# A change to a kernel

A Trainium2 kernel in raw Bass. Each change is traced through the code before it is run; then its result is given, and at the end why.

## The inputs

From the reference program:

~~~python
kernel_name = 'mk_macaron_d1_jaxref_r8_f661d2'
_drawn_inputs = setup_inputs
def setup_inputs(seed: int=0):
    np.random.seed(seed)
    _w = jnp.asarray
    def _L0_attn_setup():
        import jax, jax.numpy as jnp
        import numpy as np
        W_SEG = 256
        R = 4
        H = 16
        key = jax.random.key(seed)
        k0, k1, k2 = jax.random.split(key, 3)
        B, S, Hid = (2, 1024, 128)
        X = jax.random.normal(k0, (B, S, Hid), dtype=jnp.float32)
        Wq = jax.random.normal(k1, (Hid, Hid), dtype=jnp.float32) * 0.02
        bq = jnp.zeros((Hid,), jnp.float32)
        Wkv = jax.random.normal(k2, (Hid, 2 * Hid), dtype=jnp.float32) * 0.02
        bkv = jnp.zeros((2 * Hid,), jnp.float32)
        return {'X': X, 'Wq': Wq, 'bq': bq, 'Wkv': Wkv, 'bkv': bkv}
    _L0_attn_in = _L0_attn_setup()
    def _L0_ffn_setup():
        import jax, jax.numpy as jnp
        import numpy as np
        B, S, D, H, E = (4, 256, 128, 512, 8)
        key = jax.random.key(seed)
        ks = jax.random.split(key, 8)
        s_d = 1.0 / np.sqrt(D)
        s_h = 1.0 / np.sqrt(H)
        return {'x': jax.random.normal(ks[0], (B, S, D), dtype=jnp.float32), 'gate_w': jax.random.uniform(ks[1], (E, D), jnp.float32, -s_d, s_d), 'gate_b': jax.random.uniform(ks[2], (E,), jnp.float32, -s_d, s_d), 'w1': jax.random.uniform(ks[3], (E, H, D), jnp.float32, -s_d, s_d), 'b1': jax.random.uniform(ks[4], (E, H), jnp.float32, -s_d, s_d), 'w2': jax.random.uniform(ks[5], (E, D, H), jnp.float32, -s_h, s_h), 'b2': jax.random.uniform(ks[6], (E, D), jnp.float32, -s_h, s_h)}
    _L0_ffn_in = _L0_ffn_setup()
    _d = {'L0_attn_X': _L0_attn_in['X'], 'L0_attn_Wq': _L0_attn_in['Wq'], 'L0_attn_bq': _L0_attn_in['bq'], 'L0_attn_Wkv': _L0_attn_in['Wkv'], 'L0_attn_bkv': _L0_attn_in['bkv'], 'L0_ffn_gate_w': _L0_ffn_in['gate_w'], 'L0_ffn_gate_b': _L0_ffn_in['gate_b'], 'L0_ffn_w1': _L0_ffn_in['w1'], 'L0_ffn_b1': _L0_ffn_in['b1'], 'L0_ffn_w2': _L0_ffn_in['w2'], 'L0_ffn_b2': _L0_ffn_in['b2']}
    _x0 = _d['L0_attn_X']
    _d['L0_attn_X'] = jax.random.normal(jax.random.fold_in(jax.random.key(seed), 1), (32, 256, 128), dtype=_x0.dtype)
    del _x0
    return _d
def setup_inputs(seed=0):
    import zlib
    import numpy as np
    out = dict(_drawn_inputs(seed))
    spreads = {'L0_attn_bq': (0.0, 0.8), 'L0_attn_bkv': (0.0, 0.1)}
    factors = {'L0_attn_Wq': 8.0, 'L0_attn_Wkv': 2.919}
    for name, (base, spread) in spreads.items():
        noise = np.random.default_rng([zlib.crc32(name.encode()), seed]).standard_normal(out[name].shape)
        drawn = base * np.exp(spread * noise) if base else spread * noise
        out[name] = jnp.asarray(drawn.astype(out[name].dtype))
    for name, factor in factors.items():
        out[name] = (out[name] * factor).astype(out[name].dtype)
    return out
~~~

## The kernel

This version passes the check below. Parts that the changes do not touch are left out, as marked.

~~~python
from contextlib import ExitStack
import numpy as np
import concourse.bass as bass
from concourse import mybir
ALU = mybir.AluOpType
ACT = mybir.ActivationFunctionType
AX = mybir.AxisListType
ENGINE = mybir.EngineType
F32 = mybir.dt.float32
BF16 = mybir.dt.bfloat16
I32 = mybir.dt.int32
U32 = mybir.dt.uint32
P = 128
HEADS, HEAD_DIM, R = 16, 8, 4
CLASS_HEADS = HEADS // R
CLASS_CH = CLASS_HEADS * HEAD_DIM
ROWS = CLASS_HEADS // 2
PAIR = 2 * (HEAD_DIM + 1)
TOKENS_MAX = 8192
REGION = TOKENS_MAX // P + 1
SLOTS_MAX = 40
C_IDENT, C_TRI, C_IOTA, C_LOWER, C_HEAD, C_SLOT, C_REGION, C_EXPERT, C_END = (
# ... lines 23 to 36 left out
def macaron_kernel(nc, x, w_qkv, b_qkv, gate_w, gate_b, w1, b1, w2, b2, consts, out):
    TOKENS, D = x.shape
    E = gate_w.shape[1]
    HID = w1.shape[2]
    HC = HID // P
    CHUNKS = TOKENS // (P * R)
    TILES = TOKENS // P
    groups = {(0, 0): (0, 2), (0, 1): (2, 3), (0, 2): (5, 3), (0, 3): (8, 4), (0, 4): (12, 4),
              (1, 0): (0, 4), (1, 1): (4, 4), (1, 2): (8, 4), (1, 3): (12, 4)}
    phases = list(groups)
    phase_no = {k: i for i, k in enumerate(phases)}
    LAST = {0: 4, 1: 3}
# ... lines 49 to 53 left out
    for f in range(2):
        at = 0
        for g in range(1, LAST[f] + 1):
# ... lines 57 to 59 left out
            at = end
# ... lines 61 to 64 left out
    C_MEAN, C_RSTD, C_TOKEN = D, D + 1, D + 7
    STATS = 6
# ... lines 67 to 70 left out
    WEIGHT_SLOTS = 6
# ... lines 72 to 74 left out
    HIDDEN = 3
    SEQ = P // 2
    EPS = 1e-5
    SCALE = float(1.0 / np.sqrt(HEAD_DIM))
    QKV = 3 * CLASS_CH
    QKVG = QKV + E
    TG_MAX = max(chunks for _, chunks in groups.values()) * R
    sorted_rows = nc.dram_tensor("sorted_rows", ((1 + E * REGION) * P, W), F32, kind="Internal").ap()
    sorted_tiles = sorted_rows.rearrange("(n p) w -> n p w", p=P)
# ... lines 84 to 97 stand in the diff
    stream_no = {step: n for n, step in enumerate(stream)}
    def stream_bank(n):
        return n % 2 if stream[n][0] == "ffn0" else 0
    UNDER_WAY = 3
    pool_order = []
    for f in range(2):
        early = [("rows", (f, g), t) for g in range(LAST[f]) for t in range(groups[f, g][1] * R)]
        final = [("rows", (f, LAST[f]), t) for t in range(groups[f, LAST[f]][1] * R)]
        outs = [("out", f, i) for i in range(WORK)]
        ahead = (0, 14)[f]
        pool_order += early + outs[:ahead] + final + outs[ahead:]
    pool_no = {item: q for q, item in enumerate(pool_order)}
    def tiles_ahead_of(q):
# ... lines 111 to 120 stand in the diff
    DEVIATIONS_TILE = 68
    def number(f, i):
        return f * WORK + i
# ... lines 124 to 135 left out
    with ExitStack() as ctx:
        def sb(name, shape, dt=F32):
            return ctx.enter_context(nc.sbuf_tensor(name, shape, dt))
        def sem(name):
            return ctx.enter_context(nc.semaphore(name))
        bank = [ctx.enter_context(nc.psum_tensor(f"bank{i}", [P, 512], F32)) for i in range(2)]
        classes = ctx.enter_context(nc.psum_tensor("classes", [P, R, 512], F32))
        bank += [classes[:, r, :] for r in range(R)]
        bank += [ctx.enter_context(nc.psum_tensor(f"bank{i}", [P, 512], F32)) for i in range(6, 8)]
        cst = sb("cst", [P, C_END])
        ident = cst[:, C_IDENT:C_IDENT + P]
        expert_iota = cst[:, C_IOTA:C_IOTA + E]
        lower = cst[:, C_LOWER:C_LOWER + (E + 1) * E].rearrange("p (i e) -> p i e", e=E)
        head_mask = cst[:, C_HEAD:C_HEAD + CLASS_HEADS]
        slot_iota = cst[:, C_SLOT:C_SLOT + SLOTS_MAX]
        region_row = cst[:, C_REGION:C_REGION + E]
        expert_no = cst[:, C_EXPERT:C_EXPERT + 2 * E]
        tri = sb("tri", [P, P], BF16)
# ... lines 154 to 160 stand in the diff
        gate_b_sb = sb("gate_b_sb", [P, E])
        wqkv_sb = sb("wqkv_sb", [P, R, QKV])
        bqkv_sb = sb("bqkv_sb", [P, R, QKV])
# ... lines 164 to 174 left out
        stats_sb = sb("stats_sb", [P, CHUNKS * R, STATS])
        stats = {"ffn0": stats_sb[:], "attn": x_sb[:, :, D:D + STATS], "ffn1": stats_sb[:]}
        rstd_a = sb("rstd_a", [P, CHUNKS * R])
        mean = x_sb[:, :, C_MEAN]
        rstd = {"attn": rstd_a[:], "ffn0": x_sb[:, :, C_RSTD], "ffn1": x_sb[:, :, C_RSTD]}
        diff = sb("diff", [P, TN_MAX])
# ... lines 181 to 190 stand in the diff
        att_T = sb("att_T", [P, P])
        logits = sb("logits", [P, TG_MAX, E])
        top = sb("top", [P, TG_MAX])
# ... lines 194 to 204 left out
        before = sb("before", [P, 2 * E + 1])
# ... lines 206 to 232 left out
        inv_sum = sb("inv_sum", [P, R * CLASS_HEADS])
        attended = sb("attended", [P, 2, R * CLASS_HEADS, HEAD_DIM])
        consts_loaded, weights_loaded = sem("consts_loaded"), sem("weights_loaded")
# ... lines 236 to 242 stand in the diff
        qk_bias_loaded, k_bias_ready = sem("qk_bias_loaded"), sem("k_bias_ready")
        att_T_done, att_T_copied = sem("att_T_done"), sem("att_T_copied")
        numbered = sem("numbered")
# ... lines 246 to 254 stand in the diff
        routed, tabled = sem("routed"), sem("tabled")
        landed = [sem(f"landed{s}") for s in range(UNDER_WAY)]
        pads_stored = sem("pads_stored")
        rows_loaded = [sem(f"rows_loaded{q}") for q in range(QUADS)]
        w_staged = sem("w_staged")
        x_staged, xT_done, xT_copied = sem("x_staged"), sem("xT_done"), sem("xT_copied")
        h_done, relu_done = sem("h_done"), sem("relu_done")
        y_done, residual_ready, y_ready = sem("y_done"), sem("residual_ready"), sem("y_ready")
        y_summed = sem("y_summed")
        qkv_done, qkv_scaled, v_ready = sem("qkv_done"), sem("qkv_scaled"), sem("v_ready")
        qkT_done, q_ready, k_ready = sem("qkT_done"), sem("q_ready"), sem("k_ready")
        scores_done, shifted, exp_done = sem("scores_done"), sem("shifted"), sem("exp_done")
        probsT_done, probsT_copied = sem("probsT_done"), sem("probsT_copied")
        ctx_done, ctx_used, x2_ready = sem("ctx_done"), sem("ctx_used"), sem("x2_ready")
        block = ctx.enter_context(nc.Block())
        qkT = bank[2][:, 256:256 + 2 * P]
# ... lines 271 to 284 stand in the diff
        def load4(eng, which, table, i, top):
            _, values = nc.values_load_multi_w_load_instructions(
                table[0:1, i:i + QUAD], engines=(which,), min_val=0, max_val=top,
                skip_runtime_bounds_check_because="list_tiles makes them, within the tables for any routing")
            return values
        @block.sync
        def _(sp):
            def load_chunk(c):
                sp.dma_start(x_sb[:, c * R:(c + 1) * R, 0:D], x_chunks[:, c]).then_inc(x_loaded[c], 16)
# ... lines 294 to 315 left out
            def load_rows(f, i, n):
# ... lines 317 to 319 left out
                at = load4(sp, ENGINE.SP, tile_of[f], i, E * REGION)
# ... lines 321 to 325 left out
            def store_pads(f):
                sp.wait_ge(tabled, list_no[f, LAST[f]] + 1)
                for i in range(0, E, QUAD):
                    at = load4(sp, ENGINE.SP, pad_row[f], i, (1 + (E - 1) * REGION) * P + TOKENS)
                    for j in range(QUAD):
                        sp.dma_start(sorted_rows[bass.ds(at[j], P), :], filler[:]).then_inc(pads_stored, 16)
            for f in range(2):
                for g in range(1, LAST[f] + 1):
# ... lines 334 to 336 left out
                    wait_landed(sp, pool_no["rows", (f, g), groups[f, g][1] * R - 1])
# ... lines 338 to 345 left out
                if f == 0:
                    for lo, hi, tiles in ((0, WHOLE, SETTLED), (WHOLE, CHUNKS, WORK)):
                        wait_landed(sp, pool_no["out", 0, tiles - 1])
                        for c in range(lo, hi):
                            sp.dma_start(x_sb[:, c * R:(c + 1) * R, 0:OUT_W],
                                         x1_chunks[:, c]).then_inc(x_loaded[c], 16)
            wait_landed(sp, pool_no["out", 1, WORK - 1])
        @block.gpsimd
# ... lines 354 to 360 stand in the diff
            nc.gpsimd.memset(filler[:, 0:C_TOKEN], 0.0).then_inc(fillers_made, 1)
            nc.gpsimd.iota(filler_no, [[0, 1]], base=NOBODY, channel_multiplier=0).then_inc(fillers_made, 1)
            nc.gpsimd.memset(gate_by_class[:], 0.0).then_inc(blocks_cleared, 1)
            nc.gpsimd.memset(v_pairs[:], 0.0).then_inc(blocks_cleared, 1)
            pool.wait_ge(blocks_cleared, 2)
            for h in range(2):
                s = slice(h * SEQ, (h + 1) * SEQ)
                at = h * (HEAD_DIM + 1) + HEAD_DIM
# ... lines 369 to 373 left out
            def add_attended(c):
                pool.wait_ge(ctx_used, c + 1)
                chunk = x_sb[:, c * R:(c + 1) * R, :]
                theirs = bass.AP(chunk.tensor, chunk.offset,
# ... lines 378 to 436 stand in the diff
                if item[0] == "rows":
                    _, k, t = item
                    if t == 0:
                        pool.wait_ge(routed, phase_no[k] + 1)
                    if q >= UNDER_WAY:
                        pool.wait_ge(landed[q % UNDER_WAY], 16 * (q // UNDER_WAY))
                    pool.indirect_dma_start(
                        out=sorted_rows, out_offset=bass.IndirectOffsetOnAxis(ap=rows[k][:, t:t + 1], axis=0),
                        in_=x_sb[:, groups[k][0] * R + t, :], in_offset=None).then_inc(landed[q % UNDER_WAY], 16)
                else:
                    _, f, i = item
# ... lines 448 to 450 left out
                    pool.indirect_dma_start(
                        out=(x1, out)[f], out_offset=bass.IndirectOffsetOnAxis(ap=tile_no[:, s, :], axis=0),
                        in_=y_rows[:, s, 0:(OUT_W, D)[f]], in_offset=None, bounds_check=TOKENS - 1,
                        oob_is_err=False).then_inc(landed[q % UNDER_WAY], 16)
        @block.scalar
        def _(act):
# ... lines 457 to 470 stand in the diff
                nc.scalar.activation(xc_T[:, n % 2, :, :], bank[stream_bank(n)][:, :], ACT.Copy).then_inc(xc_copied, 1)
            def experts(f):
                def relu(i):
                    n = number(f, i)
                    act.wait_ge(h_done, n + 1)
                    for c in range(HC):
                        last = nc.scalar.activation(hT[:, n % HIDDEN, c, :], bank[n % HIDDEN][:, c * P:(c + 1) * P],
                                                    ACT.Relu,
                                                    bias=stage_w[:, n % WEIGHT_SLOTS, HID + c:HID + c + 1])
                    last.then_inc(relu_done, 1)
# ... lines 481 to 495 left out
                for i in range(WORK):
# ... lines 497 to 499 left out
                    if (f, i) == (0, DEVIATIONS_TILE + 1):
                        deviation(("attn", 0))
            def attention_step(j):
                if 0 <= j + 2 < CHUNKS:
                    n = j + 2
# ... lines 505 to 514 stand in the diff
                                             .rearrange("p (s n) -> p s n", s=3), ACT.Copy,
                                             scale=rstd_a[:, i:i + 1])
                    nc.scalar.activation(raw_x1[:, n * R:(n + 1) * R, :],
                                         bank[1][:, 0:R * QKVG].rearrange("p (r n) -> p r n", r=R)[:, :, QKV:QKVG],
                                         ACT.Copy).then_inc(qkv_scaled, 1)
                if j + 3 < CHUNKS:
                    copy_chunk("attn", j + 3)
# ... lines 522 to 526 left out
                if 0 <= j + 2 < CHUNKS:
# ... lines 528 to 530 left out
                    nc.scalar.activation(q_T[:], qkT[:, 0:P], ACT.Identity, bias=qk_bias[:, 0:1]).then_inc(q_ready, 1)
                    for h in range(CLASS_HEADS):
# ... lines 533 to 545 stand in the diff
                    if c == min(at + chunks - (at == 0), CHUNKS - 1):
                        deviation(("ffn0", at))
# ... lines 548 to 550 left out
            copy_chunk("attn", 0)
# ... lines 552 to 556 left out
        def _(dve):
            count = [0]
            def done(ins):
                count[0] += 1
                return ins.then_inc(v_done, 1)
            def own():
                dve.wait_ge(v_done, count[0])
# ... lines 564 to 566 left out
            def centre_gate():
                dve.wait_ge(gate_mean_done, 1)
                nc.vector.tensor_tensor(gate_c[:], gate_sb[:], bank[4][:, 0:E], ALU.subtract).then_inc(gate_centred, 1)
                done(nc.vector.tensor_copy(gate_mean[:], bank[4][:, 0:E]))
            def centre_qkv():
                dve.wait_ge(qkv_means_done, 1)
                dve.wait_ge(gate_centred, 1)
                nc.vector.tensor_tensor(wqkv_c[:, :, 0:QKV], wqkv_sb[:],
                                        bank[5][:, 0:R * QKV].rearrange("p (r n) -> p r n", r=R),
                                        ALU.subtract).then_inc(centred, 1)
                nc.vector.tensor_copy(wqkv_c[:, :, QKV:QKVG],
                                      gate_c[:].unsqueeze(1).to_broadcast([P, R, E])).then_inc(centred, 1)
            def gate_for_attention():
# ... lines 580 to 582 left out
                for r in range(R):
                    s = slice(r * CLASS_CH, (r + 1) * CLASS_CH)
                    nc.vector.tensor_tensor(gate_by_class[s, r, :], gate_rows[s, :], gate_mean[s, :],
                                            ALU.subtract).then_inc(gate_ready, 1)
            def bias_by_head():
                dve.wait_ge(qk_bias_loaded, 16 * R * 2)
                nc.vector.tensor_scalar(k_bias[:], head_mask, qk_bias[:, 1:2], None, ALU.mult).then_inc(k_bias_ready, 1)
# ... lines 590 to 592 left out
            def variance(step):
                use, at = step
                n = norms[step] * R
                t = slice(at * R, at * R + n)
                own()
                some = stats[use][:, t]
                me, mo = some[:, :, 1], some[:, :, 4]
                done(nc.vector.tensor_tensor(diff[:, 0:n], me, mo, ALU.subtract))
                done(nc.vector.tensor_tensor(m2[:, 0:n], some[:, :, 2], some[:, :, 5], ALU.add))
                own()
                done(nc.vector.scalar_tensor_tensor(out=square[:, 0:n], in0=diff[:, 0:n], scalar=0.25,
                                                    in1=diff[:, 0:n], op0=ALU.mult, op1=ALU.mult))
                if use != "attn":
                    done(nc.vector.scalar_tensor_tensor(out=mean[:, t], in0=diff[:, 0:n], scalar=0.5, in1=mo,
# ... lines 607 to 621 stand in the diff
                return ap.unsqueeze(2).to_broadcast([P, ap.shape[1], w])
            def logits_of(k):
                n = groups[k][1] * R
                return logits_bank(k)[:, 0:n * E].rearrange("p (t e) -> p t e", e=E)
# ... lines 626 to 633 stand in the diff
                dve.sem_inc(logits_taken, 1)
            def pick(k):
                at, chunks = groups[k]
# ... lines 637 to 656 stand in the diff
                done(nc.vector.tensor_tensor(hit[:, some], logits[:, some], per_token(top[:, some]), ALU.is_ge))
                yield
                own()
                done(nc.vector.tensor_tensor(hit[:, some], hit[:, some], per_expert(expert_iota, n), ALU.mult))
                yield
                own()
                done(nc.vector.tensor_reduce(first[:, some], hit[:, some], AX.X, ALU.min))
                yield
                own()
                if phase_no[k]:
                    dve.wait_ge(ranks_done, phase_no[k])
                nc.vector.tensor_tensor(onehot[:, some], per_expert(expert_iota, n), per_token(first[:, some]),
                                        ALU.is_equal).then_inc(onehot_ready, 1)
                yield
            def place_rows(k):
# ... lines 672 to 674 left out
                dve.wait_ge(ranks_done, phase_no[k] + 1)
# ... lines 676 to 687 left out
                nc.vector.tensor_copy(rows[k][:], rows_f[:, t]).then_inc(routed, 1)
                yield
            def list_tiles(k):
# ... lines 691 to 763 left out
            def some(steps, n):
# ... lines 765 to 769 left out
            def experts(f, chores):
# ... lines 771 to 803 left out
                def take_moments(i):
                    n, s = number(f, i), ring(f, i)
                    dve.wait_ge(y_summed, n + 1)
                    nc.vector.bn_stats(y_rows[:, s, D:OUT_W], y_rows[:, s, 0:D]).then_inc(y_ready, 1)
# ... lines 808 to 828 left out
            def attention_step(j):
                if 0 <= j - 1 < CHUNKS:
# ... lines 831 to 836 left out
                    got = bank[6][:, 0:R * ROWS * PAIR].rearrange("p (w d) -> p w d", d=HEAD_DIM + 1)
                    done(nc.vector.reciprocal(inv_sum[:], got[:, :, HEAD_DIM]))
                    own()
                    nc.vector.tensor_tensor(mine, got[:, :, 0:HEAD_DIM],
                                            inv_sum[:].unsqueeze(2).to_broadcast([P, R * CLASS_HEADS, HEAD_DIM]),
                                            ALU.mult).then_inc(ctx_used, 1)
# ... lines 843 to 848 stand in the diff
                for g in range(LAST[1]):
# ... lines 850 to 858 stand in the diff
                    m = row_max[:, 8 * s:8 * s + 8].rearrange("p (r h) -> p r h", r=2)
                    done(nc.vector.tensor_reduce(m, sc, AX.X, ALU.max))
                    own()
                    nc.vector.tensor_tensor(
                        probs[:, n % 2, 2 * s:2 * s + 2, :].rearrange("p r (h q) -> p r h q", q=SEQ), sc,
                        m.unsqueeze(3).to_broadcast([P, 2, CLASS_HEADS, SEQ]), ALU.subtract).then_inc(shifted, 1)
# ... lines 865 to 868 left out
                if 0 <= j + 2 < CHUNKS:
                    n = j + 2
                    dve.wait_ge(qkv_scaled, n + 1)
                    for b in range(2):
                        s = slice(b * SEQ, (b + 1) * SEQ)
                        for h in range(2):
# ... lines 875 to 877 left out
                            last = nc.vector.tensor_tensor(
                                v_pairs[h * SEQ:(h + 1) * SEQ, n % V_SLOTS, :, :, b, col:col + HEAD_DIM],
                                pair(qkv[:, 2, :, :]), pair(bqkv_sb[:, :, 2 * CLASS_CH:]), ALU.add)
                    last.then_inc(v_ready, 1)
                if 0 <= j - 1 < CHUNKS:
                    dve.wait_ge(att_T_done, j)
                    nc.vector.tensor_copy(att_T[:], bank[0][:, 0:P]).then_inc(att_T_copied, 1)
                if placing:
                    whole(placing)
            def first_moments(lo, hi):
                for c in range(lo, hi):
                    dve.wait_ge(x_loaded[c], 16)
                    moments("ffn0", c)
            dve.wait_ge(numbered, 2)
            first_moments(0, 1)
            centre_gate()
# ... lines 894 to 945 stand in the diff
            bias_by_head()
            dve.wait_ge(blocks_cleared, 2 + 2 * V_SLOTS)
            for j in STEPS:
# ... lines 949 to 965 stand in the diff
        def _(pe):
            def transpose_chunk(use, c):
                n = stream_no[use, c]
                pe.wait_ge(x_loaded[c], 16 if use == "ffn0" else 32)
                depth = 2 if use == "ffn0" else 1
# ... lines 971 to 974 left out
                for r in range(R):
                    last = nc.tensor.transpose(bank[stream_bank(n)][:, r * P:(r + 1) * P], x_sb[:, c * R + r, 0:D],
                                               ident)
                last.then_inc(xc_done, 1)
            def gate(c):
# ... lines 980 to 982 left out
                for r in range(R):
                    t = (c - groups[k][0]) * R + r
                    last = nc.tensor.matmul(logits_bank(k)[:, t * E:(t + 1) * E], xc_T[:, n % 2, r, :], gate_c[:],
                                            start=True, stop=True)
                last.then_inc(logits_done, 1)
            def gate_attended(c):
                k = next(k for k in phases if k[0] == 1 and groups[k][0] <= c < sum(groups[k]))
                at = (c - groups[k][0]) * R * E
# ... lines 991 to 996 left out
            def rank(k):
                n = groups[k][1] * R
                at = ranks_of(k)
                pe.wait_ge(onehot_ready, phase_no[k] + 1)
                for t in range(n):
                    later = at[:, (t + 1) * E:(n + 1) * E].rearrange("p (t e) -> p t e", e=E)
                    last = nc.tensor.matmul(later, ones[:], onehot[:, t:t + 1, :].to_broadcast([P, n - t, E]),
                                            start=(t == 0), stop=(t == n - 1), skip_group_check=True)
                    if t == 0:
                        nc.tensor.matmul(at[:, 0:n * E], tri[:], onehot[:, 0:n].rearrange("p t e -> p (t e)"),
                                         start=False, stop=False, skip_group_check=True)
                last.then_inc(ranks_done, 1)
            def experts(f, chores):
# ... lines 1010 to 1015 left out
                def hidden(i):
# ... lines 1017 to 1022 left out
                    for c in range(HC):
                        last = nc.tensor.matmul(bank[n % HIDDEN][:, c * P:(c + 1) * P],
# ... lines 1025 to 1027 left out
                def output(i):
# ... lines 1029 to 1032 left out
                    for c in range(HC):
                        last = nc.tensor.matmul(bank[4 + n % 2][:, 0:D], hT[:, n % HIDDEN, c, :],
                                                w2_sb[:, bass.ds(expert[i], 1), c, :], start=(c == 0), stop=(c == HC - 1))
                    last.then_inc(y_done, 1)
# ... lines 1037 to 1057 left out
            def attention_step(j):
                if 0 <= j + 2 < CHUNKS:
# ... lines 1060 to 1064 left out
                    for r in range(R):
                        last = nc.tensor.matmul(bank[1][:, r * QKVG:(r + 1) * QKVG], xc_T[:, m % 2, r, :],
                                                wqkv_c[:, r, :], start=True, stop=True)
                    last.then_inc(qkv_done, 1)
                if j + 3 < CHUNKS:
                    transpose_chunk("attn", j + 3)
# ... lines 1071 to 1079 stand in the diff
                    pe.wait_ge(k_ready, n + 1)
                    if n >= 1:
# ... lines 1082 to 1087 stand in the diff
                            s = slice(b * SEQ, (b + 1) * SEQ)
                            last = nc.tensor.matmul(classes[s, r, 0:CLASS_HEADS * SEQ], q_T[rows_r, s],
                                                    k_by_head[rows_r, :, s], start=True, stop=True)
                    last.then_inc(scores_done, 1)
                if 0 <= j < CHUNKS:
                    if j >= 1:
                        pe.wait_ge(ctx_used, j)
                    for s in range(2):
                        pe.wait_ge(exp_done, 2 * j + s + 1)
                        for u in range(4):
                            r, w = 2 * s + u // 2, u % 2
                            last = nc.tensor.transpose(bank[6 + s][:, u * P:(u + 1) * P],
                                                       probs[:, j % 2, r, w * P:(w + 1) * P], ident)
                        last.then_inc(probsT_done, 1)
                if 0 <= j - 1 < CHUNKS:
                    c = j - 1
                    pe.wait_ge(ctx_used, c + 1)
                    pe.wait_ge(xc_copied, CHUNKS + min(CHUNKS, j + 4))
# ... lines 1106 to 1109 left out
                if 0 <= j + 2 < CHUNKS:
                    pe.wait_ge(qkv_scaled, j + 3)
                    if j + 1 >= 0:
                        pe.wait_ge(shifted, 2 * (j + 1) + 1)
                        pe.wait_ge(q_ready, j + 2)
                        pe.wait_ge(k_ready, j + 2)
                    for s in range(2):
# ... lines 1117 to 1122 stand in the diff
                        pe.wait_ge(probsT_copied, 2 * j + s + 1)
                        for u in range(4 * s, 4 * s + 4):
                            for b in range(2):
                                q = slice(b * SEQ, (b + 1) * SEQ)
                                last = nc.tensor.matmul(bank[6][q, u * PAIR:(u + 1) * PAIR], probsT[:, u, q],
                                                        v_pairs[:, j % V_SLOTS, u // ROWS, u % ROWS, b, :],
                                                        start=True, stop=True)
                    last.then_inc(ctx_done, 1)
# ... lines 1131 to 1133 left out
            pe.wait_ge(average_made, 1)
            nc.tensor.matmul(bank[4][:, 0:E], average[:], gate_sb[:], start=True, stop=True).then_inc(gate_mean_done, 1)
# ... lines 1136 to 1154 left out
            pe.wait_ge(routed, phase_no[0, LAST[0] - 1] + 1)
# ... lines 1156 to 1164 left out
def kernel(L0_attn_X, L0_attn_Wq, L0_attn_bq, L0_attn_Wkv, L0_attn_bkv, L0_ffn_gate_w, L0_ffn_gate_b,
# ... lines 1166 to 1170 left out
    e, hid, _ = np.shape(L0_ffn_w1)
# ... lines 1172 to 1188 left out
    for name, a in arrays.items():
        a = np.ascontiguousarray(a)
        maps[f"in_{name}"] = a
        args.append(nc.dram_tensor(f"in_{name}", a.shape, mybir.dt.from_np(a.dtype), kind="ExternalInput").ap())
    args.append(nc.dram_tensor("out_x", arrays["x"].shape, F32, kind="ExternalOutput").ap())
    macaron_kernel(nc, *args)
    got = run_bass_kernel_spmd(nc, [maps], core_ids=[0])
    return got.results[0]["out_x"].reshape(shape)
~~~

## The check

Each version is built for the chip and then run in the instruction-level simulator with its race detector on. The run must end, and the outputs must be finite and agree with the reference within bounds. A version can fail by a data race, a semaphore race, a deadlock, NaN or inf, wrong values, a read of memory that it has not written, or a refusal by the build. The simulator fills memory that was never written with NaN and refuses most reads of bytes that still belong to an earlier tile.

## Change 1, to the kernel above

~~~diff
--- before.py
+++ after.py
@@ -84,14 +84,20 @@
     x1 = nc.dram_tensor("x1", (TOKENS, OUT_W), F32, kind="Internal").ap()
     x_chunks = x.rearrange("(c p r) d -> p c r d", p=P, r=R)
     x1_chunks = x1.rearrange("(c p r) d -> p c r d", p=P, r=R)
+    WHOLE = groups[0, LAST[0]][0]
+    SETTLED = WHOLE * R + E - 1
+    FIRST = 4
     norms = {**{("ffn0", at): chunks for (f, _), (at, chunks) in groups.items() if f == 0},
-             ("attn", 0): 4, ("attn", 4): groups[0, LAST[0]][0] - 4, ("attn", groups[0, LAST[0]][0]): groups[0, LAST[0]][1],
-             **{("ffn1", at): chunks for (f, _), (at, chunks) in groups.items() if f == 1}}
+             ("attn", 0): FIRST, ("attn", FIRST): WHOLE - FIRST, ("ffn1", 0): groups[1, 0][1],
+             ("attn", WHOLE): CHUNKS - WHOLE,
+             **{("ffn1", groups[1, g][0]): groups[1, g][1] for g in range(1, LAST[1] + 1)}}
     norm_no = {step: i for i, step in enumerate(norms)}
     TN_MAX = max(norms.values()) * R
-    WHOLE = groups[0, LAST[0]][0]
-    SETTLED = WHOLE * R + E - 1
     STEPS = range(-3, CHUNKS + 2)
+    NORM_TURN = {0: [("attn", FIRST)], WHOLE - 4: [("attn", WHOLE)]}
+    for (f, _), (at, chunks) in groups.items():
+        if f == 1:
+            NORM_TURN.setdefault(at + chunks + 1, []).append(("ffn1", at))
     stream = [("ffn0", c) for c in range(CHUNKS)]
     for j in STEPS:
         stream += [("attn", j + 3)] * (j + 3 < CHUNKS)
@@ -111,10 +117,9 @@
         f = int(q >= len(pool_order) // 2)
         k = q - pool_no["rows", (f, 2), 0]
         return f, max(2 * k // 3 - (7, 4)[f], 0)
-    beside_rows = {0: [("deviations", 4), ("deviations", WHOLE)] + [("add", c) for c in range(5)] + [("scale", (1, 0)), ("add", 5), ("add", 6)],
-                   2: [("add", 7)], 6: [("add", 8)], 7: [("scale", (1, 1))], 9: [("add", 9)], 12: [("add", 10)],
-                   16: [("add", 11)], 20: [("add", 12)], 21: [("scale", (1, 2))], 22: [("add", 13)],
-                   26: [("add", 14)], 30: [("add", 15)], 34: [("scale", (1, LAST[1]))]}
+    beside_rows = {0: [("add", c) for c in range(6)], 3: [("add", 6)], 7: [("add", 7)], 11: [("add", 8)],
+                   15: [("add", 9)], 17: [("add", 10)], 21: [("add", 11)], 25: [("add", 12)], 29: [("add", 13)],
+                   33: [("add", 14)], 37: [("add", 15)]}
     row = pool_no["rows", (1, 0), 0]
     beside = {row + at: todo for at, todo in beside_rows.items()}
     RANK_TILE = (1, 12)
@@ -154,7 +159,6 @@
         ones = sb("ones", [P, P], BF16)
         average = sb("average", [P, P])
         eps = sb("eps", [P, 1])
-        power = sb("power", [P, 1])
         w_pack = sb("w_pack", [P, E, PACK])
         w2_sb = sb("w2_sb", [P, E, HC, D])
         gate_sb = sb("gate_sb", [P, E])
@@ -181,10 +185,7 @@
         square = sb("square", [P, TN_MAX])
         m2 = sb("m2", [P, TN_MAX])
         var = sb("var", [P, TN_MAX])
-        std = sb("std", [P, TN_MAX])
-        pool_diff, pool_square = sb("pool_diff", [P, TN_MAX]), sb("pool_square", [P, TN_MAX])
-        pool_m2, pool_var = sb("pool_m2", [P, TN_MAX]), sb("pool_var", [P, TN_MAX])
-        exp_first = sb("exp_first", [P, 1])
+        log_var = sb("log_var", [P, TN_MAX])
         xc_T = sb("xc_T", [P, 2, R, P])
         raw = sb("raw", [P, TG_MAX, E])
         raw_x1 = sb("raw_x1", [P, CHUNKS * R, E])
@@ -236,7 +237,7 @@
         gate_loaded, gate_b_loaded = sem("gate_loaded"), sem("gate_b_loaded")
         x_loaded = [sem(f"x_loaded{c}") for c in range(CHUNKS)]
         pack_loaded, w2_loaded = sem("pack_loaded"), sem("w2_loaded")
-        average_made, eps_made, power_made = sem("average_made"), sem("eps_made"), sem("power_made")
+        average_made, eps_made = sem("average_made"), sem("eps_made")
         gate_mean_done, qkv_means_done = sem("gate_mean_done"), sem("qkv_means_done")
         gate_centred, centred = sem("gate_centred"), sem("centred")
         gate_rows_loaded, gate_ready = sem("gate_rows_loaded"), sem("gate_ready")
@@ -246,9 +247,7 @@
         fillers_made, fillers_stored = sem("fillers_made"), sem("fillers_stored")
         blocks_cleared = sem("blocks_cleared")
         v_done = sem("v_done")
-        var_ready, std_ready, rstd_ready = sem("var_ready"), sem("std_ready"), sem("rstd_ready")
-        rest_ready, logits_ready = sem("rest_ready"), sem("logits_ready")
-        g_done = sem("g_done")
+        var_ready, log_ready, rstd_ready = sem("var_ready"), sem("log_ready"), sem("rstd_ready")
         xc_done, xc_copied = sem("xc_done"), sem("xc_copied")
         logits_done, logits_taken = sem("logits_done"), sem("logits_taken")
         onehot_ready, ranks_done = sem("onehot_ready"), sem("ranks_done")
@@ -271,14 +270,14 @@
         def logits_bank(k):
             if k[0] == 0:
                 return (bank[2], bank[3], bank[2], bank[4][:, 256:512], bank[3])[k[1]]
-            return bank[3][:, 256:512]
+            return bank[5][:, 256:512]
         def ranks_of(k):
             n = (groups[k][1] * R + 1) * E
             if k[0] == 0:
                 return (bank[6], bank[7], bank[6], bank[7][:, 256:512], bank[3][:, 256:512])[k[1]][:, 0:n]
             if k[1] == LAST[1]:
                 return bank[3][:, 0:n]
-            return bank[4][:, 256:256 + n]
+            return bank[3][:, 256:256 + n]
         def wait_landed(eng, q):
             for m in range(max(q - UNDER_WAY + 1, 0), q + 1):
                 eng.wait_ge(landed[m % UNDER_WAY], 16 * (m // UNDER_WAY + 1))
@@ -354,7 +353,6 @@
         def _(pool):
             nc.gpsimd.memset(average[:], 1.0 / P).then_inc(average_made, 1)
             nc.gpsimd.memset(eps[:], EPS).then_inc(eps_made, 1)
-            nc.gpsimd.memset(power[:], -0.5).then_inc(power_made, 1)
             nc.gpsimd.iota(token_no.rearrange("p (c r) -> p c r", r=R), [[P * R, CHUNKS], [1, R]], base=0,
                            channel_multiplier=R).then_inc(numbered, 1)
             nc.gpsimd.memset(x_sb[:, :, D:C_TOKEN], 0.0).then_inc(numbered, 1)
@@ -378,59 +376,9 @@
                                  [chunk.ap[0], [W + HEAD_DIM, R], [R * HEAD_DIM, CLASS_HEADS], [1, HEAD_DIM]])
                 nc.gpsimd.tensor_tensor(theirs, theirs, attended[:, c % 2].rearrange("p (r h) d -> p r h d", r=R),
                                         ALU.add).then_inc(x2_ready, 1)
-            count = [0]
-            def done(ins):
-                count[0] += 1
-                return ins.then_inc(g_done, 1)
-            def own():
-                pool.wait_ge(g_done, count[0])
-            def variance(step):
-                use, at = step
-                n = norms[step] * R
-                t = slice(at * R, at * R + n)
-                some = stats[use][:, t]
-                me, mo = some[:, :, 1], some[:, :, 4]
-                done(nc.gpsimd.tensor_tensor(pool_diff[:, 0:n], me, mo, ALU.subtract))
-                done(nc.gpsimd.tensor_tensor(pool_m2[:, 0:n], some[:, :, 2], some[:, :, 5], ALU.add))
-                own()
-                done(nc.gpsimd.tensor_scalar(pool_diff[:, 0:n], pool_diff[:, 0:n], 0.5, None, ALU.mult))
-                done(nc.gpsimd.tensor_scalar(pool_m2[:, 0:n], pool_m2[:, 0:n], 1.0 / D, EPS, ALU.mult, ALU.add))
-                own()
-                done(nc.gpsimd.tensor_tensor(pool_square[:, 0:n], pool_diff[:, 0:n], pool_diff[:, 0:n], ALU.mult))
-                if use != "attn":
-                    done(nc.gpsimd.tensor_tensor(mean[:, t], pool_diff[:, 0:n], mo, ALU.add))
-                own()
-                done(nc.gpsimd.tensor_tensor(pool_var[:, 0:n], pool_m2[:, 0:n], pool_square[:, 0:n], ALU.add))
-                own()
-                return nc.gpsimd.tensor_tensor(rstd[use][:, t], pool_var[:, 0:n], power[:].to_broadcast([P, n]),
-                                               ALU.pow)
-            def deviations(at):
-                pool.wait_ge(power_made, 1)
-                for c in range(at, at + norms["attn", at]):
-                    pool.wait_ge(x_loaded[c], 32)
-                variance(("attn", at)).then_inc(rest_ready, 1)
-                pool.wait_ge(rest_ready, norm_no["attn", at] - norm_no["attn", 0])
-            def scale_logits(k):
-                at, n = groups[k][0] * R, groups[k][1] * R
-                pool.wait_ge(gate_b_loaded, 16)
-                pool.wait_ge(logits_taken, phase_no[k] + 1)
-                done(variance(("ffn1", groups[k][0])))
-                own()
-                pool.wait_ge(onehot_ready, phase_no[k])
-                done(nc.gpsimd.tensor_tensor(logits[:, 0:n], raw[:, 0:n],
-                                             rstd["ffn1"][:, at:at + n].unsqueeze(2).to_broadcast([P, n, E]), ALU.mult))
-                own()
-                nc.gpsimd.tensor_tensor(logits[:, 0:n], logits[:, 0:n],
-                                        gate_b_sb[:].unsqueeze(1).to_broadcast([P, n, E]),
-                                        ALU.add).then_inc(logits_ready, 1)
             for q, item in enumerate(pool_order):
-                for what, *which in beside.get(q, ()):
-                    if what == "add":
-                        add_attended(*which)
-                    elif what == "scale":
-                        scale_logits(*which)
-                    else:
-                        deviations(*which)
+                for _, c in beside.get(q, ()):
+                    add_attended(c)
                 f, tiles = tiles_ahead_of(q)
                 if tiles:
                     pool.wait_ge(relu_done, f * WORK + tiles)
@@ -457,14 +405,19 @@
             act.dma_start(cst[:], consts).then_inc(consts_loaded, 16)
             act.dma_start(gate_sb[:], gate_w).then_inc(gate_loaded, 16)
             act.dma_start(gate_b_sb[:], gate_b.partition_broadcast(P)).then_inc(gate_b_loaded, 16)
-            act.wait_ge(eps_made, 1)
-            nc.scalar.activation(exp_first[:], eps[:], ACT.Sqrt)
+            act.preload_act_table_set("natural_log_exp_and_others")
             act.dma_start(wqkv_sb[:], w_qkv).then_inc(weights_loaded, 16)
             act.dma_start(bqkv_sb[:], b_qkv.partition_broadcast(P)).then_inc(weights_loaded, 16)
             def deviation(step):
+                use, at = step
                 act.wait_ge(var_ready, norm_no[step] + 1)
                 n = norms[step] * R
-                nc.scalar.activation(std[:, 0:n], var[:, 0:n], ACT.Sqrt, bias=eps[:]).then_inc(std_ready, 1)
+                if norm_no[step]:
+                    act.wait_ge(rstd_ready, norm_no[step])
+                nc.scalar.activation(log_var[:, 0:n], var[:, 0:n], ACT.Ln, bias=eps[:]).then_inc(log_ready, 1)
+                act.wait_ge(log_ready, norm_no[step] + 1)
+                nc.scalar.activation(rstd[use][:, at * R:at * R + n], log_var[:, 0:n], ACT.Exp,
+                                     scale=-0.5).then_inc(rstd_ready, 1)
             def copy_chunk(use, c):
                 n = stream_no[use, c]
                 act.wait_ge(xc_done, n + 1)
@@ -505,10 +458,8 @@
                     act.wait_ge(qkv_done, n + 1)
                     if n >= 1:
                         act.wait_ge(v_ready, n)
-                    if n == 0:
-                        act.wait_ge(rstd_ready, norm_no["attn", 0] + 1)
-                    elif ("attn", n) in norms:
-                        act.wait_ge(rest_ready, norm_no["attn", n] - norm_no["attn", 0])
+                    if ("attn", n) in norms:
+                        act.wait_ge(rstd_ready, norm_no["attn", n] + 1)
                     for r in range(R):
                         i = n * R + r
                         nc.scalar.activation(qkv[:, :, r, :], bank[1][:, r * QKVG:r * QKVG + QKV]
@@ -533,13 +484,14 @@
                         last = nc.scalar.activation(k_by_head[:, h, :], qkT[:, P:2 * P], ACT.Identity,
                                                     bias=k_bias[:, h:h + 1], scale=head_mask[:, h:h + 1])
                     last.then_inc(k_ready, 1)
-                    if j + 2 == 0:
-                        nc.scalar.activation(exp_first[:], cst[:, C_IDENT:C_IDENT + 1], ACT.Exp)
+                for step in NORM_TURN.get(j, ()):
+                    deviation(step)
                 if 0 <= j + 1 < CHUNKS:
                     for s in range(2):
                         act.wait_ge(shifted, 2 * (j + 1) + s + 1)
                         part = probs[:, (j + 1) % 2, 2 * s:2 * s + 2, :]
                         nc.scalar.activation(part, part, ACT.Exp, scale=SCALE).then_inc(exp_done, 1)
+            act.wait_ge(eps_made, 1)
             for c in range(CHUNKS):
                 copy_chunk("ffn0", c)
                 for at, chunks in (groups[0, g] for g in range(LAST[0] + 1)):
@@ -607,15 +559,9 @@
                                                         op0=ALU.mult, op1=ALU.add))
                 own()
                 if norm_no[step]:
-                    dve.wait_ge(std_ready, norm_no[step])
+                    dve.wait_ge(rstd_ready, norm_no[step])
                 nc.vector.scalar_tensor_tensor(out=var[:, 0:n], in0=m2[:, 0:n], scalar=1.0 / D, in1=square[:, 0:n],
                                                op0=ALU.mult, op1=ALU.add).then_inc(var_ready, 1)
-            def invert(step):
-                use, at = step
-                n = norms[step] * R
-                dve.wait_ge(std_ready, norm_no[step] + 1)
-                nc.vector.reciprocal(rstd[use][:, at * R:at * R + n], std[:, 0:n]).then_inc(rstd_ready, 1)
-                dve.wait_ge(rstd_ready, norm_no[step] + 1)
             def per_expert(ap, w):
                 return ap.unsqueeze(1).to_broadcast([P, w, ap.shape[1]])
             def per_token(ap, w=E):
@@ -626,8 +572,6 @@
             def take_logits(k):
                 at, n = groups[k][0] * R, groups[k][1] * R
                 dve.wait_ge(logits_done, sum(groups[k]) + k[0] * CHUNKS)
-                if k[1]:
-                    dve.wait_ge(logits_ready, k[1])
                 own()
                 done(nc.vector.tensor_tensor(raw[:, 0:n], logits_of(k), raw_x1[:, at:at + n, :], ALU.add))
                 own()
@@ -637,20 +581,22 @@
                 n = chunks * R
                 some = slice(0, n)
                 if k[0] == 0:
-                    scale = rstd["ffn0"][:, at * R:at * R + n]
                     dve.wait_ge(logits_done, sum(groups[k]))
-                    own()
-                    done(nc.vector.tensor_tensor(logits[:, some], logits_of(k), per_token(scale), ALU.mult))
-                    own()
+                    got = logits_of(k)
+                else:
+                    got = raw[:, some]
+                use = f"ffn{k[0]}"
+                dve.wait_ge(rstd_ready, norm_no[use, at] + 1)
+                own()
+                done(nc.vector.tensor_tensor(logits[:, some], got, per_token(rstd[use][:, at * R:at * R + n]), ALU.mult))
+                yield
+                own()
+                if k[0] == 0:
                     dve.sem_inc(logits_taken, 1)
-                    yield
-                    own()
                     dve.wait_ge(gate_b_loaded, 16)
-                    done(nc.vector.tensor_tensor(logits[:, some], logits[:, some], per_expert(gate_b_sb[:], n), ALU.add))
-                    yield
-                    own()
-                else:
-                    dve.wait_ge(logits_ready, k[1] + 1)
+                done(nc.vector.tensor_tensor(logits[:, some], logits[:, some], per_expert(gate_b_sb[:], n), ALU.add))
+                yield
+                own()
                 done(nc.vector.tensor_reduce(top[:, some], logits[:, some], AX.X, ALU.max))
                 yield
                 own()
@@ -843,6 +789,11 @@
                 if 0 <= j - 2 < CHUNKS:
                     dve.wait_ge(x2_ready, j - 1)
                     moments("ffn1", j - 2)
+                for step in NORM_TURN.get(j, ()):
+                    if step[0] == "attn":
+                        for c in range(step[1], step[1] + norms[step]):
+                            dve.wait_ge(x_loaded[c], 32)
+                    variance(step)
                 if 0 <= j + 1 < CHUNKS:
                     dve.wait_ge(scores_done, j + 2)
                 placing = None
@@ -850,9 +801,8 @@
                     seen = sum(groups[1, g])
                     if j == seen + 1:
                         take_logits((1, g))
-                    if j == seen + 3:
+                    if j == seen + 2:
                         placing = place_rows((1, g))
-                        next(placing)
                 def shift(s):
                     n = j + 1
                     sc = classes[:, 2 * s:2 * s + 2, 0:CLASS_HEADS * SEQ].rearrange("p r (h q) -> p r h q", q=SEQ)
@@ -894,52 +844,42 @@
             first_moments(1, 2)
             variance(("ffn0", 0))
             first_moments(2, 3)
-            invert(("ffn0", 0))
             whole(pick((0, 0)))
             first_moments(3, 4)
             whole(place_rows((0, 0)))
             first_moments(4, 5)
             variance(("ffn0", 2))
             first_moments(5, 6)
-            invert(("ffn0", 2))
             whole(pick((0, 1)))
             first_moments(6, 8)
             whole(place_rows((0, 1)))
             variance(("ffn0", 5))
             first_moments(8, 9)
-            invert(("ffn0", 5))
             whole(pick((0, 2)))
             whole(list_tiles((0, 1)))
             whole(place_rows((0, 2)))
             first_moments(9, 12)
             variance(("ffn0", 8))
             first_moments(12, 14)
-            invert(("ffn0", 8))
             whole(pick((0, 3)))
             first_moments(14, 16)
             variance(("ffn0", 12))
             whole(place_rows((0, 3)))
             centre_qkv()
-            def inverted(step):
-                invert(step)
-                yield
             def attended_deviations():
-                for c in range(norms["attn", 0]):
+                for c in range(FIRST):
                     dve.wait_ge(x_loaded[c], 32)
-                yield
                 variance(("attn", 0))
                 yield
             def by_tile(steps, at, chores):
                 for n, step in enumerate(steps):
                     chores.setdefault(at + n // 2, []).append(step)
             last = (0, LAST[0])
-            invert(("ffn0", groups[last][0]))
             whole(pick(last))
             chores = {}
             by_tile([list_tiles((0, 2))] * 11, 0, chores)
             by_tile([place_rows(last)] * 4 + [list_tiles((0, 3))] * 11 + [list_tiles(last)] * 11, 6, chores)
-            by_tile([attended_deviations()] * 2, DEVIATIONS_TILE, chores)
-            by_tile([inverted(("attn", 0))], DEVIATIONS_TILE + 2, chores)
+            by_tile([attended_deviations()], DEVIATIONS_TILE, chores)
             dve.wait_ge(pack_loaded, 16 * (E + 2))
             experts(0, chores)
             gate_for_attention()
@@ -949,17 +889,17 @@
                 attention_step(j)
                 for g in range(LAST[1]):
                     seen = sum(groups[1, g])
-                    if j == seen + 2:
+                    if j == seen + 1:
                         whole(pick((1, g)))
                     if (1, g) in spans and g < LAST[1] - 1:
-                        if j == seen + 4:
+                        if j == seen + 3:
                             listing = list_tiles((1, g))
-                        if seen + 4 <= j < seen + 7:
+                        if seen + 3 <= j < seen + 6:
                             some(listing, 4)
             last = (1, LAST[1])
             take_logits(last)
             chores = {}
-            by_tile([list_tiles((1, LAST[1] - 1))] * 11 + [pick(last)] * 5, 1, chores)
+            by_tile([list_tiles((1, LAST[1] - 1))] * 11 + [pick(last)] * 7, 1, chores)
             by_tile([place_rows(last)] * 4 + [list_tiles(last)] * 11, RANK_TILE[1] + 2, chores)
             experts(1, chores)
         @block.tensor
@@ -1071,9 +1011,6 @@
                 if 0 <= j - 2:
                     pe.wait_ge(shifted, 2 * min(j + 1, CHUNKS))
                     gate_attended(j - 2)
-                for g in range(LAST[1]):
-                    if j == sum(groups[1, g]) + 3:
-                        rank((1, g))
                 if 0 <= j + 1 < CHUNKS:
                     n = j + 1
                     pe.wait_ge(q_ready, n + 1)
@@ -1082,6 +1019,9 @@
                         pe.wait_ge(shifted, 2 * n)
                     else:
                         pe.wait_ge(y_summed, WORK)
+                    for g in range(LAST[1]):
+                        if j == sum(groups[1, g]) + 3:
+                            pe.wait_ge(routed, phase_no[1, g] + 1)
                     for r in range(R):
                         rows_r = slice(r * CLASS_CH, (r + 1) * CLASS_CH)
                         for b in range(2):
@@ -1117,6 +1057,10 @@
                         last = nc.tensor.transpose(qkT[:, s * P:(s + 1) * P],
                                                    qkv[:, s, :, :].rearrange("p r n -> p (r n)"), ident)
                     last.then_inc(qkT_done, 1)
+                for g in range(LAST[1]):
+                    if j == sum(groups[1, g]) + 2:
+                        pe.wait_ge(shifted, 2 * min(j + 1, CHUNKS - 1) + 1)
+                        rank((1, g))
                 if 0 <= j < CHUNKS:
                     pe.wait_ge(v_ready, j + 1)
                     for s in range(2):
~~~

### Trace

1. Hunks in order.
- Constants: `WHOLE`, `SETTLED` move up, `FIRST = 4`; `norms` is reordered, `NORM_TURN` is new.
- `beside_rows`: Pool keeps only adds, at new positions.
- SBUF: `power`, `std`, `pool_*`, `exp_first` go; `log_var` comes.
- Semaphores: `std_ready`, `rest_ready`, `logits_ready`, `g_done`, `power_made` go; `log_ready` comes.
- Banks for f=1: logits from bank 3 to bank 5 columns 256:512; ranks from bank 4 to bank 3 columns 256:392.
- Pool: `variance`, `deviations`, `scale_logits` go.
- ACT: `preload_act_table_set`; `deviation` becomes Ln then Exp; calls through `NORM_TURN`; `eps_made` wait moved.
- DVE: `invert` goes, `pick` scales both f, variance moves into `attention_step`, placing and listing one step earlier.
- PE: `rank` moves later in a step but one step earlier; a `routed` wait precedes the scores.

2. Numbering. `WHOLE` = 12. `norms` gives ffn0 0..4, attn 0 = 5, attn 4 = 6 (8 chunks), ffn1 0 = 7, attn 12 = 8, ffn1 4, 8, 12 = 9, 10, 11. `NORM_TURN` gives j = 0, 5, 8, 9, 13, 17 for steps 6 to 11, and `STEPS` runs -3..17. DVE and ACT both follow the numeric order. `TN_MAX` stays 32.

3. The Ln/Exp chain. Could `var` or `log_var` be overwritten early? DVE holds `dve.wait_ge(rstd_ready, norm_no[step])` before writing `var`; ACT holds the same wait before Ln, and `log_ready` stands between Ln and Exp. Every increment of both semaphores comes from ACT in order. `bias=eps[:]` is read after `act.wait_ge(eps_made, 1)`, which precedes the first `deviation`. The Trainium skill's ScalarE page says one set, `natural_log_exp_and_others`, holds exp and ln, with Relu and Copy as filler. `exp(-0.5 ln(var+eps))` is the reciprocal root. Nothing shows how the builder treats the preload call.

4. Readers of rstd. Attention scales with `rstd_a`: n = 0 needs `rstd_ready` 6 (`deviation` at tile 69, DVE variance at tile 68). n = 4 is consumed at j = 2 and made at j = 0; n = 12 is consumed at j = 10 and made at j = 8. ffn1 rstd lands in column D+1 of `x_sb`, formerly an attn stat; those stats for chunks 4..11 are read at j = 0 and 12..15 at j = 8, before `var_ready`. Row DMAs read whole rows after `routed`, which follows `pick`, which waits `rstd_ready`. The cross-engine order is transitive.

5. Does the variance on DVE have its inputs? At j = 5, `moments("ffn1", 3)` has just been issued and `variance` starts with `own()`. At j = 0 it waits `x_loaded[4..11]` at 32; SP sends these once `SETTLED` tiles have landed, independently of attention. At j = 8, chunks 12..15 wait only for the first FFN's outputs.

6. Pool deadlock? Adds 0..5 precede the first row DMA. `routed` for (1,0) comes at the end of DVE step 6, which needs x2 of chunk 4. Step 7 needs chunk 5, which is also ahead of that DMA. Add 6 at row+3 needs `ctx_used` 7. For (1,1), q = row+16 needs `routed` from step 10; add 9 at row+15 precedes it and step 11 is fed. For (1,2), q = row+32 needs step 14; add 13 at row+29 precedes it. Add 14 and add 15 at row+33 and row+37 serve steps 16 and 17. In `tiles_ahead_of`, row+37 is k = 5, so 10//3-4 is negative and yields zero. The ring has no cycle.

7. Removed Pool waits on semaphores that stay: `x_loaded`, `gate_b_loaded`, `logits_taken`, `onehot_ready`. An add reaches `x_sb` after `ctx_used`, whose chain began with PE's `x_loaded` 32 wait. `gate_b_loaded` is waited in every f=0 `pick` by the same DVE. `raw` is now read by DVE after `own()`.

8. Ranks in bank 3. Scores occupy columns 0:256 of banks 2 to 5; the PSUM page requires guarding by bank. At j = 6 PE waits `shifted` 2·7+1 = 15, which is chunk 7's s=0 half (`classes[:, 0:2]`, banks 2 and 3), so DVE has left bank 3 before `rank((1, 0))`. Scores for chunk 7 were issued earlier in the PE step; scores for chunk 8, at j = 7, wait `routed`, hence after `place_rows` read the bank. At j = 14 the bound is 2·15+1 = 31. At j = 15 the scores block is absent, so its missing wait costs nothing. `start=True` clears only the bits; finished scores keep their data.

9. Could DVE wait for ranks before `shift(0)` and lock PE? `next(placing)` is removed, and `whole(placing)` ends the step. Lines 865 to 868 are left out, so an interleave there cannot be read. From the printed lines, PE's rank needs `shifted` 15, `onehot_ready` (end of DVE step 5) and `exp_done` 14 from ACT step 5; all come first.

10. Does `pick` lock at step 5? DVE waits `rstd_ready` 8 after both shifts. ACT step 5 passes `qkT_done` for chunk 7, for which PE needs `shifted` 13, already given, then runs `deviation`; `var_ready` 8 was sent earlier in that step. It proceeds.

11. Logits in bank 5. At j = 5 PE writes logits after `shifted` 12, then scores for chunk 6. DVE reads in `take_logits` only after `scores_done` 7, and `own()` completes that read before shift. The next `gate_attended(4)` waits `shifted` 14, later than that read. The middle groups hold.

12. Last group: `take_logits(last)` reads bank 5 after step 17, while `output` writes `bank[4 + n % 2]`. Can PE reach bank 5 first? The old home, bank 3, was not shared with those outputs. An output needs `relu_done`, from hidden tiles that need `x_staged` and `xT_copied`; if DVE makes either in `experts(1)`, the read comes first in its queue. Lines 771 to 803 and 1010 to 1032 are left out, so the producer is not visible. This stays open.

13. Chores: f=1 `pick` now yields seven times and gets `* 7`; 11+7 = 18 steps occupy tiles 1..9, before rank at tile 12. Listing (1,1) runs at j = 11, 12, 13 with 4 each, 12 ≥ 11, between placement at 10 and at 14. The attn 0 generator needs one call and gets one.

14. SBUF shrinks by seven small tensors less one. No new operand puts Pool on PSUM.

15. Weighing: no printed line gives a certain failure. The riskiest new access is the last logits read in bank 5 against the first outputs of the second FFN. Its closing line would be among those left out; the new ranks in bank 3 are closed by the `shifted` wait before `rank` and by `pe.wait_ge(routed, phase_no[1, g] + 1)` before the next scores. The forecast is a pass, with a bank conflict as the main alternative.

Verdict before the run: it passes the check (chance of passing: 75 in 100).

### Result

The version passed the check. It also gave the right result on a Trainium2 chip.

## Why change 1 passed

A near version failed with a data race:

~~~text
PsumBankConflict: PSUM bank conflict (core 0): DVE READ(classes) and the earlier PE WRITE(classes) both use PSUM bank 4, partitions 0-31, and nothing orders them: the earlier instruction is PE instruction #1165 and engine DVE is only synchronized with PE instructions through #1148.
Prior Instruction I-13390 :  PE Matmult out=[dt.float32@classes_set+1408:[[2048, 128], [1, 8]]] in=[dt.bfloat16@onehot_set+120:[[128, 128], [1, 8]], dt.bfloat16@ones_set:[[128, 128], [1, 128]]] start_tensor_calc=False stop_tensor_calc=True tile_size=(128, 128) tile_position=(0, 0)  update:S[ranks_done]++1
[cut]
~~~

From that version to this one:

~~~diff
--- before.py
+++ after.py
@@ -271,5 +271,5 @@
             if k[0] == 0:
                 return (bank[2], bank[3], bank[2], bank[4][:, 256:512], bank[3])[k[1]]
-            return bank[3][:, 256:512]
+            return bank[5][:, 256:512]
         def ranks_of(k):
             n = (groups[k][1] * R + 1) * E
@@ -278,5 +278,5 @@
             if k[1] == LAST[1]:
                 return bank[3][:, 0:n]
-            return bank[4][:, 256:256 + n]
+            return bank[3][:, 256:256 + n]
         def wait_landed(eng, q):
             for m in range(max(q - UNDER_WAY + 1, 0), q + 1):
@@ -1020,4 +1020,7 @@
                     else:
                         pe.wait_ge(y_summed, WORK)
+                    for g in range(LAST[1]):
+                        if j == sum(groups[1, g]) + 3:
+                            pe.wait_ge(routed, phase_no[1, g] + 1)
                     for r in range(R):
                         rows_r = slice(r * CLASS_CH, (r + 1) * CLASS_CH)
@@ -1027,7 +1030,4 @@
                                                     k_by_head[rows_r, :, s], start=True, stop=True)
                     last.then_inc(scores_done, 1)
-                for g in range(LAST[1]):
-                    if j == sum(groups[1, g]) + 2:
-                        rank((1, g))
                 if 0 <= j < CHUNKS:
                     if j >= 1:
@@ -1058,4 +1058,8 @@
                                                    qkv[:, s, :, :].rearrange("p r n -> p (r n)"), ident)
                     last.then_inc(qkT_done, 1)
+                for g in range(LAST[1]):
+                    if j == sum(groups[1, g]) + 2:
+                        pe.wait_ge(shifted, 2 * min(j + 1, CHUNKS - 1) + 1)
+                        rank((1, g))
                 if 0 <= j < CHUNKS:
                     pe.wait_ge(v_ready, j + 1)
~~~

In the near version `rank((1, g))` ran right after the scores of chunk j+1 and wrote `bank[4][:, 256:256 + n]`. The message's offset 1408 is 2·512 + 384: bank 4, column 384, where the last matmul of a 16-tile group (t = 15) writes. DVE still had to read banks 4 and 5 of those scores. It was synchronized only through PE #1148, while the rank matmul is #1165. The DVE access is likely `shift(1)` on `classes[:, 2:4]`; the message does not name its line.

The passing version puts ranks in bank 3, which only `shift(0)` reads among the two shifts, and holds `pe.wait_ge(shifted, 2 * min(j + 1, CHUNKS - 1) + 1)` before `rank`. At j = 6 that is 15, so chunk 7's first half is done. At j = 6 and 10 the transpose block of the step already waits the same value; at j = 14 that block is absent, and the new line alone demands 31.

On the other side, `pe.wait_ge(routed, phase_no[1, g] + 1)` keeps the next scores out of bank 3 until `place_rows` has read the ranks. Logits moved to bank 5 leave bank 3's upper half free.

The deciding rule is the message's: two engines on one PSUM bank and partitions need an order. The PSUM page states it by bank and quadrant, whatever the columns.

The trace in hindsight. The forecast was right. Step 8 decided it, with 15 at j = 6, 31 at j = 14 and the `routed` wait before chunk 8's scores; all recount correctly. Step 8 did not note that the transpose block already waits 15 and 23 at j = 6 and 10, so the new wait matters alone at j = 14.

Step 9 rested partly on a left-out interleave and step 12 on left-out producers. The simulator found no deadlock and no conflict in bank 5 between the last logits read and the second FFN's outputs; the line that orders the latter remains unprinted. The chip run gave the right result.

To carry over. When a matmul result shares a PSUM bank with data another engine reads in halves, check by bank, not column, that the write waits for the half covering that bank and that the bank's next writer and the result's reader are ordered: the writer waits for the reader, or the reader for the writer. Include the last trip, where a neighbouring block's wait may vanish.
